# A change to a kernel

A Trainium2 kernel in raw Bass. Each change is traced through the code before it is run; then its result is given, and at the end why.

## The inputs

From the reference program:

~~~python
kernel_name = 'mk_decoder_preln_d1_seqx_r4_1f12a7'
~~~

The reference program's inputs, by name, type and shape:

~~~text
x: float32 [4, 1024, 256]
ctx_1024: float32 [4, 77, 256]
itok_BxS_1_4095: int32 [4, 1024]
L0_attn_in_proj_w: float32 [1024, 256]
L0_attn_conv_w: float32 [512, 1, 4]
L0_attn_x_proj_w: float32 [96, 512]
L0_attn_dt_proj_w: float32 [512, 64]
L0_attn_dt_proj_b: float32 [512]
L0_attn_A_log: float32 [512, 16]
L0_attn_D: float32 [512]
L0_attn_out_proj_w: float32 [256, 512]
L0_xattn_Wq: float32 [256, 256]
L0_xattn_bq: float32 [256]
L0_xattn_Wk: float32 [256, 256]
L0_xattn_bk: float32 [256]
L0_xattn_Wv: float32 [256, 256]
L0_xattn_bv: float32 [256]
L0_xattn_Wo: float32 [256, 256]
L0_xattn_bo: float32 [256]
L0_ffn_gate_w: float32 [8, 256]
L0_ffn_gate_up_w: float32 [8, 2048, 256]
L0_ffn_down_w: float32 [8, 256, 1024]
~~~

## The kernel

This version passes the check below. Parts that the changes do not touch are left out, as marked.

~~~python
import numpy as np
import concourse.bass as bass
from concourse import mybir
from collections import namedtuple
from contextlib import ExitStack
F32, BF16, I32, U32 = mybir.dt.float32, mybir.dt.bfloat16, mybir.dt.int32, mybir.dt.uint32
ACT = mybir.ActivationFunctionType
ALU = mybir.AluOpType
AXX = mybir.AxisListType.X
P = 128
BANK = 512
EPS = 1e-5
EXP_LIMIT = 30.0
EXP_LN = "natural_log_exp_and_others"
SILU = "silu_and_others"
PAIRS, SINGLES = 31, 9
STEPS = PAIRS + SINGLES
# ... lines 18 to 21 left out
NSLOTS = 8 * 4096 + 2 * P * 40
# ... lines 23 to 91 left out
Parts = namedtuple("Parts", "load_constants keep_chunks pool_program act_program dve_program pe_program first last")
def mamba_phase(nc, place, ident, x, in_w, conv_w, xproj_w, dtproj_w, dtproj_b, a_log, d_vec, out_w, ident_c, c_rows_dram, x1, attention):
    NB, T, DM = x.shape
    ED, KC = conv_w.shape
    N = a_log.shape[1]
    R = dtproj_w.shape[0]
    KD = DM // P
    KE = ED // P
    CT = BANK
    TI = CT // P
    HALVES = T // CT
    NCH = NB * HALVES
    STEPS = N * KE
    TOTAL = NCH * STEPS
    ONE_ROW, C0, B0 = R, R + 32, R + 32 + N
    A_RING, BXT, HC = 6, 3, 4
    AHEAD, LAG = 4, 5
    TAIL = KC - 1
    G = 4
    NG = N // G
    xv = x.rearrange("b (c i p) d -> (b c) p i d", p=P, i=TI)
    x1v = x1.rearrange("b (c i p) d -> (b c) p i d", p=P, i=TI)
    with ExitStack() as ctx:
        def sem(name):
            return ctx.enter_context(nc.semaphore(name))
        w_in = place("m_w_in", [P, KD, 2 * ED])
        w_x = place("m_w_x", [P, KE, P])
        w_dt = place("m_w_dt", [R + 1, ED])
        w_out = place("m_w_out", [P, KE, DM])
        wconv = place("m_wconv", [P, KE, KC])
        negA = place("m_negA", [P, KE, N])
        dvec = place("m_dvec", [P, KE])
        diag = place("m_diag", [P, KE, P])
        xd_bias = place("m_xd_bias", [P, 1])
        x_in = place("m_x_in", [P, TI, DM])
        x_res = place("m_x_res", [P, TI, DM])
        stats = place("m_stats", [P, TI, 6])
        mv = place("m_mv", [P, TI, 2])
        rstd = place("m_rstd", [P, TI])
        nmean = place("m_nmean", [P, TI])
        xnT = place("m_xnT", [P, KD, CT])
        xc = place("m_xc", [P, KE, CT])
        tail = place("m_tail", [P, KE, TAIL])
        tail_sum = place("m_tail_sum", [P, KE, TAIL])
        tail_tmp = place("m_tail_tmp", [P, KE, TAIL])
        xd_rows = place("m_xd_rows", [P, CT])
        bT = place("m_bT", [P, 2, TI, N])
        delta = [place(f"m_delta{n}", [P, KE, CT]) for n in range(2)]
        uT = [place(f"m_uT{n}", [P, TI, ED]) for n in range(2)]
        zT = [place(f"m_zT{n}", [P, TI, ED]) for n in range(2)]
        ygT = place("m_ygT", [P, KE, CT])
        u = place("m_u", [P, KE, CT])
        bxT = place("m_bxT", [P, BXT, TI, ED])
        a_ring = place("m_a_ring", [P, A_RING, CT])
        h_ring = place("m_h_ring", [P, 2, KE, CT])
        hc_ring = place("m_hc_ring", [P, HC, 2, CT])
        carry = place("m_carry", [P, N, KE])
        c_bc = place("m_c_bc", [P, N, CT])
        ps = ctx.enter_context(nc.psum_tensor("m_ps", [P, 8, BANK], F32))
        parts = attention(sem, ident, ps)
        Y, BX, J = 0, 4, 6
        x_loaded, w_in_loaded, consts = sem("m_x_loaded"), sem("m_w_in_loaded"), sem("m_consts")
        res_loaded, x1_stored = sem("m_res_loaded"), sem("m_x1_stored")
        blank, blanked, diag_ready = sem("m_blank"), sem("m_blanked"), sem("m_diag_ready")
        negA_ready = sem("m_negA_ready")
        ln_step, log_done, rstd_ready, xn_ready = sem("m_ln_step"), sem("m_log_done"), sem("m_rstd_ready"), sem("m_xn_ready")
        xt_done, in_done, z_done = sem("m_xt_done"), sem("m_in_done"), sem("m_z_done")
        yt_done, xp_done, bt_done = sem("m_yt_done"), sem("m_xp_done"), sem("m_bt_done")
        dt_done, ut_done, out_done = sem("m_dt_done"), sem("m_ut_done"), sem("m_out_done")
        emptied = [sem("m_emptied0"), sem("m_emptied1")]
        conv_step, tail_step, tail_added = sem("m_conv_step"), sem("m_tail_step"), sem("m_tail_added")
# ... lines 163 to 168 stand in the diff
        d_done, gated = sem("m_d_done"), sem("m_gated")
        N_CONST = 16 * 9
        LN = 2 * TI + 2
        bank_of = {"XT": (0, 1), "IN": (0, 1, 0, 1), "YT": (0, 0, 0, 0), "Z": (1, 0, 1, 0), "XP": (1,), "BT": (0,),
                   "DT": (1, 0, 1, 0), "UT": (1, 0, 1, 0), "OUT": (1, 0)}
        LN_AT = (51, 52, 53, 54)
        AGGR_AT = 60
        EPS_AT = 60
        RSTD_AT = 62
        APPLY_AT = 63
# ... lines 179 to 181 left out
        CONV_AT = (8, 9, 10, 11, 13, 14, 15, 16, 17, 18, 19, 20, 21, 23, 23, 24)
        D_AT = (7, 11, 15, 19)
        YT_AT = (21, 22, 23, 24)
        SILU_AT = 25
        Z_AT = (25, 26, 59, 61)
        XP_AT = 27
# ... lines 188 to 192 left out
        XT_OUT_AT = (2, 2)
# ... lines 194 to 199 left out
        BOUND_AT = (34, 35, 39, 40)
        DT_OUT_AT = (37, 38, 42, 43)
        EXP_AT = (35, 36, 40, 41)
        LN1_AT = (36, 37, 41, 42)
        fill_at = {"XT": XT_AT, "IN": IN_AT, "YT": YT_AT, "Z": Z_AT, "XP": (XP_AT,), "BT": (BT_AT,), "DT": DT_AT,
                   "UT": UT_AT, "OUT": OUT_AT}
# ... lines 206 to 227 stand in the diff
                attend(g)
        block = ctx.enter_context(nc.Block())
        @block.sync
        def _(sp):
            sp.dma_start(x_in[:], xv[0]).then_inc(x_loaded, 16)
            sp.dma_start(ident[:], ident_c).then_inc(w_in_loaded, 16)
            sp.dma_start(w_in[:], in_w.rearrange("(c p) e -> p c e", p=P)).then_inc(w_in_loaded, 16)
            xw = xproj_w.rearrange("(c p) f -> p c f", p=P)
            for dst, src in [(wconv[:], conv_w.rearrange("(c p) k -> p c k", p=P)),
                             (w_x[:, :, 0:R], xw[:, :, 0:R]),
                             (w_x[:, :, C0:C0 + N], xw[:, :, R + N:R + 2 * N]),
                             (w_x[:, :, B0:B0 + N], xw[:, :, R:R + N]),
                             (w_dt[0:R, :], dtproj_w), (w_dt[R:R + 1, :], dtproj_b),
                             (negA[:], a_log.rearrange("(c p) n -> p c n", p=P)), (dvec[:], d_vec),
                             (w_out[:], out_w.rearrange("(c p) d -> p c d", p=P))]:
                sp.dma_start(dst, src).then_inc(consts, 16)
            def c_rows(h):
                return c_rows_dram[(h + 1) // HALVES, :, ((h + 1) % HALVES) * CT:((h + 1) % HALVES + 1) * CT]
            def load_c(h, g):
                if h >= 0:
                    sp.wait_ge(hc_done, (STEPS * h + (g + 1) * G * KE) // 2)
                src = c_rows(h)[g * G:(g + 1) * G, :]
                sp.dma_start(c_bc[:, g * G:(g + 1) * G, :],
                             src.unsqueeze(0).to_broadcast([P, G, CT])).then_inc(cb_loaded[g], 16)
            for h in range(-1, NCH + 1):
                has_p, has_e = h + 1 < NCH, h - 1 >= 0
                if h + 2 < NCH:
                    sp.wait_ge(xt_done, KD * (h + 2))
                    sp.dma_start(x_in[:], xv[h + 2]).then_inc(x_loaded, 16)
                if h == NCH - 1:
                    sp.wait_ge(z_done, TI * NCH)
                    sp.wait_ge(ut_done, KE * NCH)
                    sp.wait_ge(dt_done, KE * NCH)
                    sp.wait_ge(a_ready, STEPS * (NCH - 1))
                    sp.wait_ge(bxT_ready, STEPS * (NCH - 1))
# ... lines 263 to 268 left out
                if has_p:
                    wait_emptied(sp, "XP", h + 1)
                    sp.dma_start(c_rows(h), xd_rows[C0:C0 + N, :]).then_inc(c_stored, 16)
                    sp.wait_ge(c_stored, 16 * (h + 2))
# ... lines 273 to 278 left out
                if has_p:
                    load_c(h, NG - 1)
            sp.wait_ge(x1_stored, 16 * NCH)
            parts.keep_chunks(sp)
        @block.gpsimd
        def _(pool):
            p = nc.gpsimd
            p.memset(w_x[:, :, R:C0], 0.0).then_inc(blank, 1)
            p.memset(xd_bias[:], 0.0).then_inc(blank, 1)
            pool.wait_ge(blank, 2)
            p.memset(xd_bias[ONE_ROW:ONE_ROW + 1, :], 1.0).then_inc(blanked, 1)
            pool.wait_ge(blanked, 1)
            def tail_sums(c):
                n = 5 * (c // HALVES)
                def w(k, width):
                    return wconv[:, :, k:k + 1].to_broadcast([P, KE, width])
                wait_emptied(pool, "IN", c - 1, KE - 1)
                wait_emptied(pool, "IN", c - 1, KE - 2)
                p.tensor_tensor(tail_sum[:], tail[:], w(0, TAIL), ALU.mult).then_inc(tail_step, 1)
                for k in range(1, TAIL):
                    some = TAIL - k
                    if k > 1:
                        pool.wait_ge(tail_step, n + 2 * k - 1)
                    p.tensor_tensor(tail_tmp[:, :, 0:some], tail[:, :, k:TAIL], w(k, some), ALU.mult).then_inc(tail_step, 1)
                    pool.wait_ge(tail_step, n + 2 * k)
                    p.tensor_tensor(tail_sum[:, :, 0:some], tail_sum[:, :, 0:some], tail_tmp[:, :, 0:some],
                                    ALU.add).then_inc(tail_step, 1)
            def pair(k):
                s = 2 * k
                c, n, e = s // STEPS, s % STEPS // KE, s % KE
                if e == 0 and n % G == 0:
                    pool.wait_ge(cb_loaded[n // G], 16 * (c + 1))
                pool.wait_ge(scan_done, s + 2)
                if c % HALVES == 0 and e + 2 == KE:
                    p.tensor_copy(carry[:, n, :], h_ring[:, n % 2, :, CT - 1]).then_inc(carried, 1)
                if k >= HC:
# ... lines 315 to 333 stand in the diff
                        pool.wait_ge(tail_step, 5 * (c // HALVES) + 5)
                        wait_emptied(pool, "IN", c, KE - 1)
                        wait_emptied(pool, "IN", c, KE - 2)
# ... lines 337 to 344 stand in the diff
        @block.scalar
        def _(act):
            a = nc.scalar
            def emptying(kind, c, i, done, count, out, **kw):
                act.wait_ge(done, count)
                empties(a.activation(out, kw.pop("src", bank(kind, c, i)), kw.pop("func", ACT.Copy), **kw), kind, c, i)
            def a_step(k):
                c, n, e = k // STEPS, k % STEPS // KE, k % KE
                if n == 0:
                    wait_emptied(act, "DT", c, e)
                if k >= A_RING:
                    act.wait_ge(scan_done, k - A_RING + 1)
                a.activation(a_ring[:, k % A_RING, :], delta[c % 2][:, e, :], ACT.Exp,
                             scale=negA[:, e, n:n + 1]).then_inc(a_ready, 1)
            def scale_u(k):
                c, n, i = k // STEPS, k % STEPS // KE, k % KE
                row = k // KE
                if n == 0 and i == 0:
                    wait_emptied(act, "UT", c, KE - 1)
                    wait_emptied(act, "UT", c, KE - 2)
                    wait_emptied(act, "BT", c)
                if i == 0 and row >= BXT:
                    act.wait_ge(bx_done, KE * (row - BXT) + KE)
                a.activation(bxT[:, row % BXT, i, :], uT[c % 2][:, i, :], ACT.Copy,
                             scale=bT[:, c % 2, i, n:n + 1]).then_inc(bxT_ready, 1)
            def softplus_exp(c, e):
                act.wait_ge(bounded, KE * c + e + 1)
                a.activation(delta[c % 2][:, e, :], delta[c % 2][:, e, :], ACT.Exp).then_inc(exp_done, 1)
# ... lines 373 to 436 stand in the diff
                        if s == LN1_AT[e]:
                            softplus_ln(c, e)
                    for e in range(KE):
# ... lines 440 to 447 stand in the diff
        def _(dve):
            v = nc.vector
            def scan(k):
                c, n, e = k // STEPS, k % STEPS // KE, k % KE
                row = k // KE
                dve.wait_ge(a_ready, k + 1)
                dve.wait_ge(bx_done, k + 1)
                if k >= 2 * KE:
                    dve.wait_ge(hc_done, (k - 2 * KE) // 2 + 1)
                    gone = row - 2
                    if e == 0 and gone // N % HALVES == 0:
                        dve.wait_ge(carried, gone // (N * HALVES) * N + gone % N + 1)
                initial = carry[:, n, e:e + 1] if c % HALVES else 0.0
                if c % HALVES and e == 0:
# ... lines 462 to 512 stand in the diff
                                conv(c, e, k)
                    for i in range(TI):
                        if s == Z_OUT_AT[i]:
                            dve.wait_ge(z_done, TI * c + i + 1)
                            if i == 0 and c >= 2:
                                dve.wait_ge(yt_done, KE * (c - 1))
# ... lines 519 to 533 stand in the diff
                            dve.wait_ge(out_done, 2 * (h - 1) + i + 1)
                            dve.wait_ge(res_loaded, 16 * h)
                            r = x_res[:, 2 * i:2 * i + 2, :]
                            empties(v.tensor_tensor(r, bank("OUT", h - 1, i).rearrange("p (i d) -> p i d", d=DM), r,
                                                    ALU.add), "OUT", h - 1, i)
            slots(slot, parts.dve_program(dve))
        @block.tensor
# ... lines 541 to 547 stand in the diff
                for i in range(TI):
                    last = t.transpose(out[:, i * P:(i + 1) * P], src(i), ident[:])
                last.then_inc(done, 1)
            def bx(k):
                row, e = k // KE, k % KE
                if e == 0:
# ... lines 554 to 556 left out
                turned(ps[:, BX + k % 2, :], lambda i: bxT[:, row % BXT, i, e * P:(e + 1) * P], bx_done)
            def y(k):
                c, n, e = k // STEPS, k % STEPS // KE, k % KE
                pe.wait_ge(hc_done, k // 2 + 1)
                for i in range(TI):
                    if n == 0 and e == 0 and c > 0:
                        pe.wait_ge(gated, TI * (c - 1) + i + 1)
                    last = t.matmul(ps[:, Y + i, e * P:(e + 1) * P], hc_ring[:, k // 2 % HC, e % 2, i * P:(i + 1) * P],
                                    ident[:], is_transpose=True, start=(n == 0 and e == 0), stop=(n == N - 1),
                                    skip_group_check=True)
                last.then_inc(y_done, 1)
            def d_term(c, e):
                if c == 0 and e == 0:
                    pe.wait_ge(diag_ready, KE)
                for i in range(TI):
# ... lines 572 to 579 stand in the diff
                    base = STEPS * h
                    if s < LAG:
                        if base + s - LAG >= 0:
                            y(base + s - LAG)
                    elif s in (7, 8):
                        y(base + 2 * s - 14)
                        y(base + 2 * s - 13)
                    elif s > 8:
                        y(base + s - LAG)
                if has_s:
                    for e in range(KE):
# ... lines 591 to 614 stand in the diff
                            if e == 0:
                                pe.wait_ge(gated, TI * h)
                            turned(begin("YT", h - 1, e), lambda j: zT[(h - 1) % 2][:, j, e * P:(e + 1) * P], yt_done)
                if has_p:
# ... lines 619 to 647 stand in the diff
                            if s == OUT_AT[i // 2] + 2 * (i % 2) + k // 2:
                                if i == 0 and k == 0:
                                    wait_emptied(pe, "YT", h - 1, KE - 1)
                                if i % 2 == 0 and k == 0:
                                    begin("OUT", h - 1, i // 2)
                                last = t.matmul(bank("OUT", h - 1, i // 2)[:, i % 2 * DM:(i % 2 + 1) * DM],
                                                ygT[:, k, i * P:(i + 1) * P], w_out[:, k, :], start=(k == 0),
                                                stop=(k == KE - 1))
                                if i % 2 == 1 and k == KE - 1:
                                    last.then_inc(out_done, 1)
            pe.wait_ge(w_in_loaded, 32)
            turn = parts.pe_program(pe)
            def attend(g):
                if g == ATTEND_AT[0, 6][0]:
                    pe.wait_ge(scan_done, TOTAL)
                if g == -1:
                    pe.wait_ge(gated, TI * NCH)
                if g == 0:
                    for n in range(2):
                        pe.wait_ge(emptied[n], fills[n])
                turn(g)
            slots(slot, attend)
def attention_parts(nc, place, weights, sem, ident, ps, experts, x1, ctx_t, pos, wq, wk, wv, wo, bq, bk, bv, bo, head_mask_c, v_mask_c,
                    inv_freq_c, gate_w, rank_c, route_c, rec_c, blank_c, steps_c, x2, xn2, spare, slots, tables):
    NBR, T, DM = x1.shape
    M = ctx_t.shape[1] // NBR
    NH, HD, E = 16, 16, gate_w.shape[1]
    HP = NH // 2
    KD = DM // P
    CH = BANK
    TI = CH // P
    NC = NBR * T // CH
    CB = T // CH
    HM = HP // 2 * M
# ... lines 682 to 684 left out
    REP = 3
# ... lines 686 to 695 left out
    TOTAL = HT * NC
    HALVES = 2 * NC
    FIRST = -2 * HT
# ... lines 699 to 703 left out
    X_RING = 5
# ... lines 705 to 718 left out
    xn, xnT = place("t_xn", [P, TI, DM]), place("t_xnT", [P, KD, CH])
# ... lines 720 to 727 left out
    lg, cand, where, both, upto = (place(f"t_{n}", [P, E, TI]) for n in ("lg", "cand", "where", "both", "upto"))
# ... lines 729 to 739 left out
    S_BANK, J_BANK, O_BANK, T_BANK = 0, 4, 5, 6
    angle_consts, k_consts, consts = sem("t_angle_consts"), sem("t_k_consts"), sem("t_consts")
# ... lines 742 to 744 left out
    x_loaded = sem("t_x_loaded")
    ln1, log1, rstd1_ready, xn_ready = sem("t_ln1"), sem("t_log1"), sem("t_rstd1_ready"), sem("t_xn_ready")
    ln2, log2, rstd2_ready, xn2_ready = sem("t_ln2"), sem("t_log2"), sem("t_rstd2_ready"), sem("t_xn2_ready")
    nmr2_ready = sem("t_nmr2_ready")
    xt_done, q_done, qt_done = sem("t_xt_done"), sem("t_q_done"), sem("t_qt_done")
    out_done, nt_done, lg_done = sem("t_out_done"), sem("t_nt_done"), sem("t_lg_done")
    emptied = sem("t_emptied")
# ... lines 752 to 758 left out
    blanked, zeroed, tabled = sem("t_blanked"), sem("t_zeroed"), sem("t_tabled")
    x2_stored, xn2_kept = sem("t_x2_stored"), sem("t_xn2_kept")
    V_FILLS = NBR * UNITS // 2
    N_ANGLE, N_K, N_CONST = 16 * 2, 16 * (3 + REP * KD), 16 * 12
    LN, ROPE = 2 * TI + 1, 6
# ... lines 764 to 769 left out
    nth = {job: n for n, job in enumerate(job for g in range(FIRST, TOTAL) for job in jobs(g))}
    C5, C6, C7 = NC - 3, NC - 2, NC - 1
    nth["RK", C5, 0] = len(nth)
    def wait_emptied(eng, kind, c, i=0):
        eng.wait_ge(emptied, nth[kind, c, i] + 1)
# ... lines 775 to 801 left out
    def late_bank(kind, c, i=0):
        return ps[:, (J_BANK, T_BANK + 1)[LATE[kind, c, i][0]], :]
    def wait_late(eng, kind, c, i=0):
        b, n = LATE[kind, c, i]
        eng.wait_ge(late[b], n + 1)
    def late_emptied(ins, kind, c, i=0):
        ins.then_inc(late[LATE[kind, c, i][0]], 1)
# ... lines 809 to 812 left out
    def load_x(sp, c):
        if c:
            sp.wait_ge(x_loaded, 16 * c)
        sp.dma_start(xa[c % X_RING][:], x1c[c]).then_inc(x_loaded, 16)
    def load_constants(sp):
        load_x(sp, 0)
        for loaded, pairs in (
# ... lines 820 to 832 left out
            for dst, src in pairs:
                sp.dma_start(dst, src).then_inc(loaded, 16)
# ... lines 835 to 895 left out
    def pool_program(pool):
# ... lines 897 to 905 left out
        def normalise(g):
            pool.wait_ge(recip_done, g + 1)
            tt(probs_of(g), probs_of(g), rtotal[:, g % 2, :].unsqueeze(2).to_broadcast([P, HP, M]),
               ALU.mult).then_inc(norm_done, 1)
        def half(t, n):
            return t[:].rearrange("p i (h d) -> p i h d", d=HD)[:, :, :, n * HD // 2:(n + 1) * HD // 2]
        def rope(c, k):
# ... lines 913 to 922 left out
            ins = (lambda: tt(rope_a[:], half(q_in, 0), table(cos_t), ALU.mult),
# ... lines 924 to 988 left out
    def act_program(act):
        a = nc.scalar
        def root(rstd, chain, log, c, ready):
            act.wait_ge(chain, LN * c + LN)
            a.activation(rstd[:], rstd[:], ACT.Ln).then_inc(log, 1)
            act.wait_ge(log, c + 1)
            a.activation(rstd[:], rstd[:], ACT.Exp, scale=-0.5).then_inc(ready, 1)
        def apply(c, out, nmr, rstd, nmr_ready, ready):
            act.wait_ge(nmr_ready, c + 1)
            for i in range(TI):
                a.activation(out[:, i, :], xa[c % X_RING][:, i, :], ACT.Identity, bias=nmr[:, i:i + 1],
                             scale=rstd[:, i:i + 1]).then_inc(ready, 1)
        def exps(g):
# ... lines 1002 to 1005 left out
            src, dst = scores_of(g), probs_of(g)
# ... lines 1007 to 1010 left out
        def turned(h, u):
            k, n = UNITS * h + u, ROWS[u]
            act.wait_ge(tr_done, k + 1)
            if k >= T_RING:
                act.wait_ge(pv_done, k - T_RING + 1)
            a.activation(pT[0:n, k % T_RING, :], ps[0:n, T_BANK + k % 2, :], ACT.Copy).then_inc(tr_evac, 1)
# ... lines 1017 to 1148 left out
        def measure(c, i, st, chain):
            v.bn_stats(st[:, i, :], xa[c % X_RING][:, i, :]).then_inc(chain, 1)
        def spread(c, st, mv, rstd, chain):
            for i in range(TI):
                dve.wait_ge(chain, LN * c + i + 1)
                v.bn_aggr(mv[:, i, :], st[:, i, :]).then_inc(chain, 1)
            dve.wait_ge(chain, LN * c + 2 * TI)
            v.tensor_scalar(rstd[:], mv[:, :, 1], EPS, None, ALU.add).then_inc(chain, 1)
# ... lines 1157 to 1178 left out
        done = [0]
# ... lines 1180 to 1449 left out
        def turned(src, done, bank=job_bank):
            for i in range(TI):
                last = t.transpose(bank[:, i * P:(i + 1) * P], src(i), ident[:])
            last.then_inc(done, 1)
        def projected(i, src, w, done, bank=job_bank):
# ... lines 1455 to 1530 left out
        def late_job(kind, c, i=0):
# ... lines 1532 to 1617 left out
def expert_weights(place, sem, tables, slots, gate_up_w, down_w):
    E, D, F2 = gate_up_w.shape
    KD, KF = D // P, F2 // 2 // P
# ... lines 1621 to 1642 left out
def experts_parts(nc, place, sem, ident, weights, xn2, tables, out, ps, gu_at, y_at, x_at, tabled, exp_done, o_evac, late_j,
# ... lines 1644 to 1646 left out
    _, E, KF, D = w2.shape
    F = KF * P
    KD = D // P
    X_RING = 4
# ... lines 1651 to 1662 left out
    x_loaded = [sem(f"e_x_loaded{i}") for i in range(X_RING)]
# ... lines 1664 to 1715 left out
        def turn_x(s):
            n = len(tiles_of(s)) * P
            act.wait_ge(x_turned, s + 1)
            nc.scalar.activation(xT[:, s % 2, :, 0:n], x_bank(s)[:, 0:KD * n].rearrange("p (c t) -> p c t", c=KD),
                                 ACT.Copy).then_inc(xT_ready, 1)
# ... lines 1721 to 1762 left out
        def turn_x(s):
            n = len(tiles_of(s))
            pe.wait_ge(x_loaded[s % X_RING], 16 * loads_of[s])
            if s == 0:
                pe.wait_ge(emptied, jobs_done)
            if s == 1:
                pe.wait_ge(tr_evac, units * halves)
            if s:
                pe.wait_ge(xT_ready, s)
            for c in range(KD):
                for i in range(n):
                    last = t.transpose(x_bank(s)[:, (c * n + i) * P:(c * n + i + 1) * P],
                                       xg[:, s % X_RING, i, c * P:(c + 1) * P], ident[:])
            last.then_inc(x_turned, 1)
# ... lines 1777 to 1823 left out
def decoder_layer(nc, a, out):
    NB, T, DM = a["x"].shape
    N = a["a_log"].shape[1]
    NTOK = NB * T
    E, F2 = a["gate_up_w"].shape[0], a["gate_up_w"].shape[2]
    NT = NTOK // P
    c_rows = nc.dram_tensor("c_rows", (NB, N, T), F32).ap()
# ... lines 1831 to 1834 left out
    with ExitStack() as ctx:
        tables = ctx.enter_context(nc.sbuf_tensor("tables", [1, 3, STEPS], I32))
        start = -(-nc.sbuf_base // 32) * 32
        ctx.enter_context(nc.sbuf_tensor("arena", [P, ARENA], F32))
        def place(name, shape, dt=F32):
            return nc.alloc_sbuf_tensor_at(name, shape, dt, offset=start + 4 * MAP[name])
        def sem(name):
            return ctx.enter_context(nc.semaphore(name))
        ident = place("m_ident", [P, P])
# ... lines 1844 to 1853 left out
def kernel(**inputs):
# ... lines 1855 to 1857 left out
    B, T, D = i["x"].shape
    ED, _, KC = i["L0_attn_conv_w"].shape
    N = i["L0_attn_A_log"].shape[1]
    E = i["L0_ffn_gate_w"].shape[0]
    HD = 16
    NTOK = B * T
# ... lines 1864 to 1867 left out
    M = i["ctx_1024"].shape[1]
    G = -(-(P // HD) * M // P)
# ... lines 1870 to 1874 left out
        ident=np.eye(P, dtype=f32),
# ... lines 1876 to 1884 left out
        blank=np.stack([NTOK + np.arange(NSLOTS) % P, np.zeros(NSLOTS)], 1).astype(f32).reshape(P, -1),
# ... lines 1886 to 1898 left out
~~~

## The check

Each version is built for the chip and then run in the instruction-level simulator with its race detector on. The run must end, and the outputs must be finite and agree with the reference within bounds. A version can fail by a data race, a semaphore race, a deadlock, NaN or inf, wrong values, a read of memory that it has not written, or a refusal by the build. The simulator fills memory that was never written with NaN and refuses most reads of bytes that still belong to an earlier tile. The race detector takes semaphore waits and drains, with what follows from them, as order. Queue order serves between TensorE's matmuls and transposes, except in the row-tile case below; on another engine it does not order a compute instruction's write after an earlier compute instruction's read, whatever the distance. It also counts as data races, when nothing orders them, two engines on one PSUM bank and 32-partition quadrant, reads included; two matmuls from different row tiles of one tiling mode into one bank and quadrant; and two Pool instructions in which different Q7 cores both read or both write the same 16 partitions, the cores being counted from each operand's start partition. A wait on an engine's compute instruction covers its earlier compute instructions. Most reads of SBUF or PSUM bytes last written under another tensor's name are refused, padding included.

## Change 1, to the kernel above

~~~diff
--- before.py
+++ after.py
@@ -163,6 +163,7 @@
         silu_done, z_silu = sem("m_silu_done"), sem("m_z_silu")
         c_stored = sem("m_c_stored")
         cb_loaded = [sem(f"m_cb_loaded{g}") for g in range(NG)]
+        tapped = sem("m_tapped")
         bounded, exp_done, ln_done, u_done = sem("m_bounded"), sem("m_exp_done"), sem("m_ln_done"), sem("m_u_done")
         a_ready, bxT_ready, bx_done = sem("m_a_ready"), sem("m_bxT_ready"), sem("m_bx_done")
         scan_done, hc_done, y_done, carried = sem("m_scan_done"), sem("m_hc_done"), sem("m_y_done"), sem("m_carried")
@@ -206,22 +207,28 @@
         order = sorted(((kind, i) for kind, at in fill_at.items() for i in range(len(at))),
                        key=lambda f: fill_at[f[0]][f[1]])
         nth, fills = {}, [0, 0]
-        for h in range(-1, NCH + 1):
+        for h in range(0, NCH + 1):
             for kind, i in order:
                 c = h - 1 if kind in ("YT", "OUT") else h + 1
                 if 0 <= c < NCH:
                     nth[kind, c, i] = fills[bank_of[kind][i]]
                     fills[bank_of[kind][i]] += 1
+        first_bank = {"XT": (J, J + 1), "IN": (Y, Y + 1, Y + 2, Y + 3), "Z": (J, J + 1, BX, BX + 1), "XP": (Y,),
+                      "BT": (Y + 1,), "DT": (J, J + 1, BX, BX + 1), "UT": (Y + 2, Y + 3, Y, Y + 1)}
+        first_emptied = {kind: sem(f"m_first_{kind.lower()}") for kind in first_bank}
         def bank(kind, c, i=0):
-            return ps[:, J + bank_of[kind][i], :]
+            return ps[:, J + bank_of[kind][i] if c or kind not in first_bank else first_bank[kind][i], :]
         def wait_emptied(eng, kind, c, i=0):
-            eng.wait_ge(emptied[bank_of[kind][i]], nth[kind, c, i] + 1)
+            if c == 0 and kind in first_bank:
+                eng.wait_ge(first_emptied[kind], i + 1)
+            else:
+                eng.wait_ge(emptied[bank_of[kind][i]], nth[kind, c, i] + 1)
         def empties(ins, kind, c, i=0):
-            ins.then_inc(emptied[bank_of[kind][i]], 1)
+            ins.then_inc(first_emptied[kind] if c == 0 and kind in first_bank else emptied[bank_of[kind][i]], 1)
         def slots(body, attend):
             for h in range(-2, NCH + 1):
                 for s in range(STEPS):
-                    body(h, s, STEPS * h + s, 0 <= h + 1 < NCH, 0 <= h < NCH, h - 1 >= 0)
+                    body(h, s, STEPS * h + s, 0 < h + 1 < NCH, 0 <= h < NCH, h - 1 >= 0)
                     for g in ATTEND_AT.get((h - NCH, s), ()):
                         attend(g)
             for g in range(0, parts.last):
@@ -315,19 +322,29 @@
                     pool.wait_ge(y_done, 2 * (k - HC) + 2)
                 p.tensor_tensor(hc_ring[:, k % HC, :, :], h_ring[:, n % 2, e:e + 2, :],
                                 c_bc[:, n, :].unsqueeze(1).to_broadcast([P, 2, CT]), ALU.mult).then_inc(hc_done, 1)
+            def normalise(c):
+                pool.wait_ge(rstd_ready, c + 1)
+                for i in range(TI):
+                    p.tensor_scalar(x_in[:, i, :], x_in[:, i, :], nmean[:, i:i + 1], rstd[:, i:i + 1],
+                                    ALU.add, ALU.mult).then_inc(xn_ready, 1)
+            def delta_x(c, e):
+                wait_emptied(pool, "DT", c, e)
+                p.tensor_tensor(u[:, e, :], delta[c % 2][:, e, :], xc[:, e, :], ALU.mult).then_inc(u_done, 1)
+            def opening():
+                pool.wait_ge(consts, N_CONST)
+                for e in range(KE):
+                    p.tensor_tensor(diag[:, e, :], ident[:], dvec[:, e:e + 1].to_broadcast([P, P]),
+                                    ALU.mult).then_inc(diag_ready, 1)
+                normalise(1)
+                for e in range(KE):
+                    delta_x(0, e)
             def slot(h, s, at, has_p, has_s, has_e):
                 c = h + 1
-                if s == APPLY_AT and h + 2 < NCH:
-                    pool.wait_ge(rstd_ready, h + 3)
-                    for i in range(TI):
-                        p.tensor_scalar(x_in[:, i, :], x_in[:, i, :], nmean[:, i:i + 1], rstd[:, i:i + 1],
-                                        ALU.add, ALU.mult).then_inc(xn_ready, 1)
+                if h == -1 and s == 0:
+                    opening()
+                if s == APPLY_AT and h != -1 and h + 2 < NCH:
+                    normalise(h + 2)
                 if has_p:
-                    if c == 0 and s == 0:
-                        pool.wait_ge(consts, N_CONST)
-                        for e in range(KE):
-                            p.tensor_tensor(diag[:, e, :], ident[:], dvec[:, e:e + 1].to_broadcast([P, P]),
-                                            ALU.mult).then_inc(diag_ready, 1)
                     if s == 0 and c % HALVES:
                         tail_sums(c)
                     if s == SILU_AT and c % HALVES:
@@ -337,8 +354,7 @@
                         p.tensor_tensor(xc[:, :, 0:TAIL], xc[:, :, 0:TAIL], tail_sum[:], ALU.add).then_inc(tail_added, 1)
                     for e in range(KE):
                         if s == U_AT[e]:
-                            wait_emptied(pool, "DT", c, e)
-                            p.tensor_tensor(u[:, e, :], delta[c % 2][:, e, :], xc[:, e, :], ALU.mult).then_inc(u_done, 1)
+                            delta_x(c, e)
                 if has_s and s % 2 == 1:
                     pair(at // 2)
             slots(slot, parts.pool_program(pool))
@@ -373,64 +389,98 @@
             def softplus_ln(c, e):
                 act.wait_ge(exp_done, KE * c + e + 1)
                 a.activation(delta[c % 2][:, e, :], delta[c % 2][:, e, :], ACT.Ln, bias=1.0).then_inc(ln_done, 1)
+            def root(c):
+                act.wait_ge(ln_step, LN * c + LN)
+                a.activation(rstd[:], rstd[:], ACT.Ln).then_inc(log_done, 1)
+                act.wait_ge(log_done, c + 1)
+                a.activation(rstd[:], rstd[:], ACT.Exp, scale=-0.5).then_inc(rstd_ready, 1)
+            def x_proj_out(c):
+                emptying("XP", c, 0, xp_done, c + 1, xd_rows[:], func=ACT.Identity, bias=xd_bias[:])
+            def b_out(c):
+                emptying("BT", c, 0, bt_done, c + 1, bT[:, c % 2, :, :],
+                         src=bank("BT", c).rearrange("p (i f) -> p i f", f=P)[:, :, B0:B0 + N])
+            def u_out(c, e):
+                emptying("UT", c, e, ut_done, KE * c + e + 1, uT[c % 2][:, :, e * P:(e + 1) * P],
+                         src=bank("UT", c, e).rearrange("p (i f) -> p i f", f=P))
+            def opening():
+                def silu(e):
+                    wait_emptied(act, "IN", 0, e)
+                    a.activation(xc[:, e, :], xc[:, e, :], ACT.Silu).then_inc(silu_done, 1)
+                def tap(e):
+                    act.wait_ge(in_done, e + 1)
+                    a.activation(xc[:, e, :], bank("IN", 0, e), ACT.Copy,
+                                 scale=wconv[:, e, TAIL:TAIL + 1]).then_inc(tapped, 1)
+                def gate(i):
+                    emptying("Z", 0, i, z_done, i + 1, zT[0][:, i, :], func=ACT.Silu)
+                for i in range(KD):
+                    emptying("XT", 0, i, xt_done, i + 1, xnT[:, i, :])
+                act.wait_ge(consts, N_CONST)
+                a.activation(negA[:], negA[:], ACT.Exp).then_inc(negA_ready, 1)
+                act.wait_ge(negA_ready, 1)
+                a.activation(negA[:], negA[:], ACT.Copy, scale=-1.0).then_inc(negA_ready, 1)
+                act.wait_ge(negA_ready, 2)
+                a.preload_act_table_set(SILU)
+                for e in range(KE):
+                    tap(e)
+                silu(0)
+                gate(0)
+                silu(1)
+                gate(1)
+                silu(2)
+                gate(2)
+                silu(3)
+                act.wait_ge(blanked, 1)
+                x_proj_out(0)
+                gate(3)
+                a.preload_act_table_set(EXP_LN)
+                b_out(0)
+                root(1)
+                for e in range(KE):
+                    softplus_exp(0, e)
+                    softplus_ln(0, e)
+                for e in range(KE):
+                    u_out(0, e)
             def slot(h, s, at, has_p, has_s, has_e):
+                if h == -1 and s == 0:
+                    opening()
                 if 0 <= at + AHEAD < TOTAL:
                     a_step(at + AHEAD)
                 if 0 <= at + AHEAD + KE < TOTAL:
                     scale_u(at + AHEAD + KE)
                 c = h + 1
-                if s == RSTD_AT and h + 2 < NCH:
-                    act.wait_ge(ln_step, LN * (h + 2) + LN)
-                    a.activation(rstd[:], rstd[:], ACT.Ln).then_inc(log_done, 1)
-                    act.wait_ge(log_done, h + 3)
-                    a.activation(rstd[:], rstd[:], ACT.Exp, scale=-0.5).then_inc(rstd_ready, 1)
+                if s == RSTD_AT and h != -1 and h + 2 < NCH:
+                    root(h + 2)
                 if has_p:
                     for i in range(KD):
                         if s == XT_OUT_AT[i]:
                             act.wait_ge(z_done, TI * c)
                             emptying("XT", c, i, xt_done, KD * c + i + 1, xnT[:, i, :])
-                    if c == 0 and s == XT_OUT_AT[1]:
-                        act.wait_ge(consts, N_CONST)
-                        a.activation(negA[:], negA[:], ACT.Exp).then_inc(negA_ready, 1)
-                        act.wait_ge(negA_ready, 1)
-                        a.activation(negA[:], negA[:], ACT.Copy, scale=-1.0).then_inc(negA_ready, 1)
-                        act.wait_ge(negA_ready, 2)
-                        a.preload_act_table_set(SILU)
-                    if c == 0:
-                        for e in range(KE):
-                            if s == CONV_AT[KC * e + KC - 1] + 1:
-                                wait_emptied(act, "IN", c, e)
-                                a.activation(xc[:, e, :], xc[:, e, :], ACT.Silu).then_inc(silu_done, 1)
                 if has_e:
                     for i in range(KE):
                         if s == YT_OUT_AT[i]:
                             if i == 0 and h >= 2:
                                 act.wait_ge(out_done, 2 * (h - 1))
                             emptying("YT", h - 1, i, yt_done, KE * (h - 1) + i + 1, ygT[:, i, :])
-                if s == SILU_AT and (has_p or has_s):
-                    if c and has_p:
+                if s == SILU_AT and h >= 0 and (has_p or has_s):
+                    if has_p:
                         if c % HALVES:
                             act.wait_ge(tail_added, c // HALVES + 1)
                         else:
                             wait_emptied(act, "IN", c, KE - 1)
                             wait_emptied(act, "IN", c, KE - 2)
                         a.activation(xc[:], xc[:], ACT.Silu).then_inc(silu_done, 1)
-                    if has_s:
+                    if has_s and h:
                         for i in (TI - 2, TI - 1):
                             wait_emptied(act, "Z", h, i)
                         a.activation(zT[h % 2][:, :, :], zT[h % 2][:, :, :], ACT.Silu).then_inc(z_silu, 1)
                     a.preload_act_table_set(EXP_LN)
                 if has_p:
                     if s == XP_OUT_AT:
-                        if c == 0:
-                            act.wait_ge(blanked, 1)
-                        else:
-                            act.wait_ge(c_stored, 16 * c)
-                            act.wait_ge(dt_done, KE * c)
-                        emptying("XP", c, 0, xp_done, c + 1, xd_rows[:], func=ACT.Identity, bias=xd_bias[:])
+                        act.wait_ge(c_stored, 16 * c)
+                        act.wait_ge(dt_done, KE * c)
+                        x_proj_out(c)
                     if s == BT_OUT_AT:
-                        emptying("BT", c, 0, bt_done, c + 1, bT[:, c % 2, :, :],
-                                 src=bank("BT", c).rearrange("p (i f) -> p i f", f=P)[:, :, B0:B0 + N])
+                        b_out(c)
                     for e in range(KE):
                         if s == EXP_AT[e]:
                             softplus_exp(c, e)
@@ -440,8 +490,7 @@
                         if s == UT_OUT_AT[e]:
                             if e == 0 and c >= 2:
                                 act.wait_ge(bxT_ready, STEPS * (c - 1))
-                            emptying("UT", c, e, ut_done, KE * c + e + 1, uT[c % 2][:, :, e * P:(e + 1) * P],
-                                     src=bank("UT", c, e).rearrange("p (i f) -> p i f", f=P))
+                            u_out(c, e)
             a.preload_act_table_set(EXP_LN)
             slots(slot, parts.act_program(act))
         @block.vector
@@ -462,51 +511,89 @@
                     dve.wait_ge(carried, c // HALVES * N + n + 1)
                 v.tensor_tensor_scan(h_ring[:, n % 2, e, :], a_ring[:, k % A_RING, :], ps[:, BX + k % 2, :], initial,
                                      ALU.mult, ALU.add).then_inc(scan_done, 1)
+            def keep_tail(c, e):
+                v.tensor_copy(tail[:, e, :], bank("IN", c, e)[:, CT - TAIL:CT])
             def conv(c, e, k):
-                done = TAIL * (KE * c + e)
+                done = TAIL * (KE * c + e) - KE if c else (TAIL - 1) * e - 1
                 src, tap = bank("IN", c, e), TAIL - k
                 if k == 0:
                     dve.wait_ge(in_done, KE * c + e + 1)
-                    if c:
-                        dve.wait_ge(d_done, KE * (c - 1) + e + 1)
+                    dve.wait_ge(d_done, KE * (c - 1) + e + 1)
                     v.tensor_scalar(xc[:, e, :], src, wconv[:, e, tap:tap + 1], None, ALU.mult).then_inc(conv_step, 1)
                     if c % HALVES == 0:
-                        v.tensor_copy(tail[:, e, :], src[:, CT - TAIL:CT])
+                        keep_tail(c, e)
                     return
-                dve.wait_ge(conv_step, done + k)
+                if c == 0 and k == 1:
+                    dve.wait_ge(tapped, e + 1)
+                else:
+                    dve.wait_ge(conv_step, done + k)
                 ins = v.scalar_tensor_tensor(out=xc[:, e, k:CT], in0=src[:, 0:CT - k], scalar=wconv[:, e, tap:tap + 1],
                                              in1=xc[:, e, k:CT], op0=ALU.mult, op1=ALU.add)
                 if k < TAIL:
                     ins.then_inc(conv_step, 1)
                 else:
                     empties(ins, "IN", c, e)
+            def measure(c, i):
+                dve.wait_ge(x_loaded, 16 * (c + 1))
+                v.bn_stats(stats[:, i, :], x_in[:, i, :]).then_inc(ln_step, 1)
+            def aggregate(c):
+                for i in range(TI):
+                    dve.wait_ge(ln_step, LN * c + i + 1)
+                    v.bn_aggr(mv[:, i, :], stats[:, i, :]).then_inc(ln_step, 1)
+            def spread(c):
+                dve.wait_ge(ln_step, LN * c + 2 * TI)
+                if c:
+                    dve.wait_ge(xn_ready, TI * c)
+                v.tensor_scalar(rstd[:], mv[:, :, 1], EPS, None, ALU.add).then_inc(ln_step, 1)
+                v.tensor_scalar(nmean[:], mv[:, :, 0], -1.0, None, ALU.mult).then_inc(ln_step, 1)
+            def bound(c, e):
+                dve.wait_ge(dt_done, KE * c + e + 1)
+                if c >= 2:
+                    dve.wait_ge(a_ready, STEPS * (c - 1))
+                v.tensor_scalar(delta[c % 2][:, e, :], bank("DT", c, e), EXP_LIMIT, None, ALU.min).then_inc(bounded, 1)
+            def delta_out(c, e):
+                dve.wait_ge(ln_done, KE * c + e + 1)
+                empties(v.tensor_tensor(delta[c % 2][:, e, :], bank("DT", c, e), delta[c % 2][:, e, :], ALU.max),
+                        "DT", c, e)
+            def opening():
+                dve.wait_ge(consts, N_CONST)
+                for e in range(KE):
+                    dve.wait_ge(in_done, e + 1)
+                    keep_tail(0, e)
+                    for k in range(1, KC):
+                        conv(0, e, k)
+                for i in range(TI):
+                    measure(1, i)
+                aggregate(1)
+                spread(1)
+                for e in range(KE):
+                    bound(0, e)
+                for e in range(KE):
+                    delta_out(0, e)
             def slot(h, s, at, has_p, has_s, has_e):
                 if has_s:
                     scan(at)
+                if h == -1 and s == 0:
+                    opening()
                 c = h + 1
-                if h + 2 < NCH:
-                    n = LN * (h + 2)
+                if h != -1 and h + 2 < NCH:
                     for i in range(TI):
                         if s == LN_AT[i]:
-                            dve.wait_ge(x_loaded, 16 * (h + 3))
-                            v.bn_stats(stats[:, i, :], x_in[:, i, :]).then_inc(ln_step, 1)
+                            measure(h + 2, i)
                     if s == AGGR_AT:
-                        for i in range(TI):
-                            dve.wait_ge(ln_step, n + i + 1)
-                            v.bn_aggr(mv[:, i, :], stats[:, i, :]).then_inc(ln_step, 1)
+                        aggregate(h + 2)
                     if s == EPS_AT:
-                        dve.wait_ge(ln_step, n + 2 * TI)
-                        v.tensor_scalar(rstd[:], mv[:, :, 1], EPS, None, ALU.add).then_inc(ln_step, 1)
-                        v.tensor_scalar(nmean[:], mv[:, :, 0], -1.0, None, ALU.mult).then_inc(ln_step, 1)
+                        spread(h + 2)
                 if has_e and s in GATE_AT:
                     dve.wait_ge(y_done, STEPS * h)
-                    dve.wait_ge(z_silu, h)
+                    if h == 1:
+                        wait_emptied(dve, "Z", 0, TI - 1)
+                    else:
+                        dve.wait_ge(z_silu, h - 1)
                     for i in (0, 1) if s == GATE_AT[0] else (2, 3):
                         z = zT[(h - 1) % 2][:, i, :]
                         v.tensor_tensor(z, ps[:, Y + i, :], z, ALU.mult).then_inc(gated, 1)
                 if has_p:
-                    if c == 0 and s == 0:
-                        dve.wait_ge(consts, N_CONST)
                     for e in range(KE):
                         for k in range(KC):
                             if s == CONV_AT[KC * e + k]:
@@ -519,15 +606,9 @@
                             empties(v.tensor_copy(zT[c % 2][:, i, :], bank("Z", c, i)), "Z", c, i)
                     for e in range(KE):
                         if s == BOUND_AT[e]:
-                            dve.wait_ge(dt_done, KE * c + e + 1)
-                            if c >= 2:
-                                dve.wait_ge(a_ready, STEPS * (c - 1))
-                            v.tensor_scalar(delta[c % 2][:, e, :], bank("DT", c, e), EXP_LIMIT, None,
-                                            ALU.min).then_inc(bounded, 1)
+                            bound(c, e)
                         if s == DT_OUT_AT[e]:
-                            dve.wait_ge(ln_done, KE * c + e + 1)
-                            empties(v.tensor_tensor(delta[c % 2][:, e, :], bank("DT", c, e), delta[c % 2][:, e, :],
-                                                    ALU.max), "DT", c, e)
+                            delta_out(c, e)
                 if has_e:
                     for i in range(2):
                         if s == OUT_OUT_AT[i]:
@@ -541,7 +622,7 @@
         def _(pe):
             t = nc.tensor
             def begin(kind, c, i=0):
-                if nth[kind, c, i]:
+                if (kind, c, i) in nth and nth[kind, c, i]:
                     pe.wait_ge(emptied[bank_of[kind][i]], nth[kind, c, i])
                 return bank(kind, c, i)
             def turned(out, src, done):
@@ -572,8 +653,72 @@
                     last = t.matmul(ps[:, Y + i, e * P:(e + 1) * P], xc[:, e, i * P:(i + 1) * P], diag[:, e, :],
                                     start=False, stop=False, skip_group_check=True)
                 last.then_inc(d_done, 1)
+            def turn_x(c, i):
+                pe.wait_ge(xn_ready, TI * c + TI)
+                turned(begin("XT", c, i), lambda j: x_in[:, j, i * P:(i + 1) * P], xt_done)
+            def project_x(c, e, k):
+                if e == 0 and k == 0:
+                    wait_emptied(pe, "XT", c, 0)
+                    wait_emptied(pe, "XT", c, 1)
+                out = begin("IN", c, e) if k == 0 else bank("IN", c, e)
+                last = t.matmul(out, w_in[:, k, e * P:(e + 1) * P], xnT[:, k, :], start=(k == 0), stop=(k == KD - 1))
+                if k == KD - 1:
+                    last.then_inc(in_done, 1)
+            def project_z(c, i, k):
+                out = begin("Z", c, i) if k == 0 else bank("Z", c, i)
+                last = t.matmul(out, xnT[:, k, i * P:(i + 1) * P], w_in[:, k, ED:2 * ED], start=(k == 0),
+                                stop=(k == KD - 1))
+                if k == KD - 1:
+                    last.then_inc(z_done, 1)
+            def project_xc(c, k):
+                if c == 0 and k == 0:
+                    pe.wait_ge(consts, N_CONST)
+                    pe.wait_ge(blank, 1)
+                pe.wait_ge(silu_done, k + 1 if c == 0 else KE + c)
+                if k == 0:
+                    begin("XP", c)
+                last = t.matmul(bank("XP", c), w_x[:, k, :], xc[:, k, :], start=(k == 0), stop=(k == KE - 1))
+                if k == KE - 1:
+                    last.then_inc(xp_done, 1)
+            def turn_b(c):
+                wait_emptied(pe, "XP", c)
+                turned(begin("BT", c), lambda j: xd_rows[:, j * P:(j + 1) * P], bt_done)
+            def project_dt(c, e):
+                t.matmul(begin("DT", c, e), w_dt[:, e * P:(e + 1) * P], xd_rows[0:R + 1, :], start=True,
+                         stop=True).then_inc(dt_done, 1)
+            def turn_u(c, e):
+                pe.wait_ge(u_done, KE * c + e + 1)
+                turned(begin("UT", c, e), lambda j: u[:, e, j * P:(j + 1) * P], ut_done)
+            def opening():
+                def gate(i):
+                    for k in range(KD):
+                        project_z(0, i, k)
+                for i in range(KD):
+                    turn_x(0, i)
+                for e in range(KE):
+                    for k in range(KD):
+                        project_x(0, e, k)
+                gate(0)
+                gate(1)
+                project_xc(0, 0)
+                project_xc(0, 1)
+                gate(2)
+                project_xc(0, 2)
+                gate(3)
+                project_xc(0, 3)
+                wait_emptied(pe, "XP", 0)
+                for e in range(KE):
+                    if e == KE - 1:
+                        wait_emptied(pe, "Z", 0, e)
+                    project_dt(0, e)
+                turn_b(0)
+                wait_emptied(pe, "BT", 0)
+                for e in range(KE):
+                    turn_u(0, e)
             def slot(h, s, at, has_p, has_s, has_e):
                 c = h + 1
+                if h == -1 and s == 0:
+                    opening()
                 if 0 <= at + 1 < TOTAL:
                     bx(at + 1)
                 if has_s or (h == NCH and s < LAG):
@@ -591,24 +736,13 @@
                         if s == D_AT[e]:
                             d_term(h, e)
                 if has_p:
-                    if c == 0 and s == XP_AT:
-                        pe.wait_ge(consts, N_CONST)
-                        pe.wait_ge(blank, 1)
                     for i in range(KD):
                         if s == XT_AT[i]:
-                            pe.wait_ge(xn_ready, TI * c + TI)
-                            turned(begin("XT", c, i), lambda j: x_in[:, j, i * P:(i + 1) * P], xt_done)
+                            turn_x(c, i)
                     for e in range(KE):
                         for k in range(KD):
                             if s == IN_AT[e] + k:
-                                if e == 0 and k == 0:
-                                    wait_emptied(pe, "XT", c, 0)
-                                    wait_emptied(pe, "XT", c, 1)
-                                out = begin("IN", c, e) if k == 0 else bank("IN", c, e)
-                                last = t.matmul(out, w_in[:, k, e * P:(e + 1) * P], xnT[:, k, :], start=(k == 0),
-                                                stop=(k == KD - 1))
-                                if k == KD - 1:
-                                    last.then_inc(in_done, 1)
+                                project_x(c, e, k)
                 if has_e:
                     for e in range(KE):
                         if s == YT_AT[e]:
@@ -619,29 +753,17 @@
                     for i in range(TI):
                         for k in range(KD):
                             if s == Z_AT[i] + k:
-                                out = begin("Z", c, i) if k == 0 else bank("Z", c, i)
-                                last = t.matmul(out, xnT[:, k, i * P:(i + 1) * P], w_in[:, k, ED:2 * ED], start=(k == 0),
-                                                stop=(k == KD - 1))
-                                if k == KD - 1:
-                                    last.then_inc(z_done, 1)
+                                project_z(c, i, k)
                     for k in range(KE):
                         if s == XP_AT + k:
-                            pe.wait_ge(silu_done, k + 1 if c == 0 else KE + c)
-                            if k == 0:
-                                begin("XP", c)
-                            last = t.matmul(bank("XP", c), w_x[:, k, :], xc[:, k, :], start=(k == 0), stop=(k == KE - 1))
-                            if k == KE - 1:
-                                last.then_inc(xp_done, 1)
+                            project_xc(c, k)
                     if s == BT_AT:
-                        wait_emptied(pe, "XP", c)
-                        turned(begin("BT", c), lambda j: xd_rows[:, j * P:(j + 1) * P], bt_done)
+                        turn_b(c)
                     for e in range(KE):
                         if s == DT_AT[e]:
-                            t.matmul(begin("DT", c, e), w_dt[:, e * P:(e + 1) * P], xd_rows[0:R + 1, :], start=True,
-                                     stop=True).then_inc(dt_done, 1)
+                            project_dt(c, e)
                         if s == UT_AT[e]:
-                            pe.wait_ge(u_done, KE * c + e + 1)
-                            turned(begin("UT", c, e), lambda j: u[:, e, j * P:(j + 1) * P], ut_done)
+                            turn_u(c, e)
                 if has_e:
                     for i in range(TI):
                         for k in range(KE):
~~~

### Trace

1. Hunks in order.
- 163: new semaphore `tapped`.
- 206: `nth`/`fills` are counted from h=0. `first_bank` gives chunk 0 its own banks (XT 6,7; IN 0-3; Z 6,7,4,5; XP 0; BT 1; DT 6,7,4,5; UT 2,3,0,1), each kind with a `first_emptied` semaphore. `has_p` is now false at h=-1.
- 315/337: Pool gets `normalise`, `delta_x`, `opening` (diag, x_in, u).
- 373/440: ACT gets `root`, output helpers and `opening`, with `tap(e)` reading the IN banks. The zT gating is split by h.
- 462/519: DVE gets `keep_tail`, a new conv count, `measure`/`aggregate`/`spread`/`bound`/`delta_out` and `opening`. The gate wait becomes `h - 1`.
- 541/572/591/619: PE helpers, `opening`, and `begin` guarded by `in nth`.

2. Bank counts. With h starting at 0, YT/OUT have c=-1 at h=0 and are skipped, and the other kinds start at c=1. So `emptied` counts only fills that increment it, because `empties` sends c=0 of the first kinds to `first_emptied`. YT and OUT of chunk 0 are absent from `first_bank` and enter at h=1. The final wait `emptied[n], fills[n]` agrees with this.

3. PE reuse of banks in the opening. Z0 and Z1 go into banks 6 and 7 after `wait_emptied(pe, "XT", c, 0)` and `1`. XP goes into bank 0 after `silu_done` 1, and silu(0) waits for first IN at 1, which is DVE's last tap. ACT's own tap(0) is earlier on ACT. DT0, DT1 and DT2 (banks 6, 7, 4) follow the XP wait, and ACT runs gate(0..2) before `x_proj_out(0)`. DT3 (bank 5) has `wait_emptied(pe, "Z", 0, e)`, value 4. BT (bank 1) is covered by silu_done 2. UT0 and UT1 (banks 2, 3) are covered by silu_done 3 and 4, UT2 (bank 0) by the XP wait, and UT3 (bank 1) by the BT wait. PE's reuse is closed line by line.

4. Does h=0 meet leftovers? bx(0) writes bank 4, which DVE read for DT2. PE's `turn_u(0,3)` waited for u_done 4, and Pool reached that only through DT emptied 4. The same wait covers XT(1) in banks 6 and 7. y(0) in banks 0-3 waits for hc_done 1, which follows scan, bx and bxT_ready, after ACT's UT reads. This is ordered.

5. Conv counts. Chunk 0 gives two increments per e (k=1 and k=2), 8 in all. For c=0, done = 2e-1, so k=2 waits 2e+1 and k=3 waits 2e+2, each the exact previous increment. For c=1, e=0, done = 12-4 = 8, k=0 raises it to 9, and k=1 waits 9. For c=1, e=3, done = 17 and k=1 waits 18. Correct.

6. Who may read an IN bank at once? For c=0 the k=0 tap moved to ACT:
`act.wait_ge(in_done, e + 1)` then `a.activation(xc[:, e, :], bank("IN", 0, e), ACT.Copy, ...).then_inc(tapped, 1)`.
DVE runs: `dve.wait_ge(in_done, e + 1)`, `keep_tail(0, e)`, then conv k=1, which waits `tapped, e + 1`.
The conv taps therefore follow ACT. `keep_tail` does not: it is `v.tensor_copy(tail[:, e, :], bank("IN", c, e)[:, CT - TAIL:CT])`, issued before the tapped wait and carrying no increment.
For e=0, DVE has waited for consts and in_done 1. ACT has waited for consts, negA_ready 2 and in_done 1. Both then read bank 0 on all 128 partitions, and neither waited for the other. Could ACT's silu or another wait put the copy first? ACT before tap(0) waits for nothing from DVE after `spread(0)`. Could DVE be behind tap(0)? Nothing before `keep_tail(0, 0)` waits on ACT work that late.

7. Middle and last trips. For e=1, DVE has passed tapped 1 through conv(0,0,1), while tap(1) is a later ACT instruction waiting only for in_done 2. `keep_tail(0,1)` on bank 1 is unordered with it. For e=3, taps run ahead of silu(0) on ACT, and DVE knows only tapped 3 when it copies from bank 3, so it is again unordered. The Trainium skill's PSUM page says two different engines in one bank and 32-partition quadrant collide even when both read, disjoint columns included. The check counts it as a data race. Previously DVE did both the k=0 tap and the tail copy.

8. Can anything stop the run earlier? SP loads x(1) on xt_done 2, and `measure(1)` then gets x_loaded 32. `spread(1)` waits for xn_ready 4, from normalise(0) during h=-2. `root(1)` waits ln_step 20, LN being 10. Pool's normalise(1) waits rstd_ready 2 and precedes delta_x. DVE's `bound` needs dt_done only, and `delta_out` needs ACT's ln_done. ACT's gate(2) waits z_done 3, which PE reaches after silu_done 2; x_proj_out follows PE's gate(3) and silu 4. No cycle.

9. xd_rows for chunk 1. DT now precedes BT on PE, so dt_done 4 no longer covers turn_b's read. ACT itself waited for bt_done 1 in `b_out(0)`, so that write is ordered.

10. The gate counts. z_silu is first raised at h=1. At h=2 the gate waits for 1, and at h=1 it waits for first Z 4, with all four chunk-0 rows already through Silu. This holds.

11. Weighing. Most of the rearrangement holds. The pair `keep_tail(0, e)` and `tap(e)` touches one PSUM bank from DVE and ACT with no wait between them, on every schedule and for all four e, and early in the run. No hang, uninitialised read or illegal operand was found before it. The forecast is that the race detector reports a PSUM bank conflict in the opening.

Verdict before the run: it fails with a data race (chance of passing: 4 in 100).

### Result

The version failed with a data race.

~~~text
PsumBankConflict: PSUM bank conflict (core 0): Activation READ(m_ps) and the earlier DVE READ(m_ps) both use PSUM bank 0, partitions 0-31, and nothing orders them: the earlier instruction is DVE instruction #11 and engine Activation is only synchronized with DVE instructions through #10.
Prior Instruction I-7897 : DVE TensorCopy wait:S[m_in_done]>=1 out=[dt.float32@m_tail_73_set:[[12, 128], [1, 3]]] in=[dt.float32@m_ps_set+509:[[4096, 128], [1, 3]]] 
Current Instruction I-4074 : ACT Activation wait:S[m_in_done]>=1 out=[dt.float32@m_xc_72_set:[[2048, 128], [1, 512]]] in=[dt.float32@m_ps_set:[[4096, 128], [1, 512]], 0, dt.float32@m_wconv_60_set+3:[[16, 128], [1, 1]], 0] func=ActivationFunctionType.Copy  update:S[m_tapped]++1
~~~

## Trying a fix

Step 6 found this fault: DVE #11, I-7897, is `keep_tail(0, 0)`, and I-4074 is `tap(0)`, both reading bank 0. Every `keep_tail(0, e)` must follow ACT's read; moving its wait to `tapped` orders all four and also implies `in_done`, without holding ACT back.

~~~diff
--- before.py
+++ after.py
@@ -559,5 +559,5 @@
                 dve.wait_ge(consts, N_CONST)
                 for e in range(KE):
-                    dve.wait_ge(in_done, e + 1)
+                    dve.wait_ge(tapped, e + 1)
                     keep_tail(0, e)
                     for k in range(1, KC):
~~~

`tap(e)` itself waits for `in_done` at e + 1, so count e + 1 of `tapped` orders both PE's fill and ACT's read before the tail copy and the later taps. All four `tap(e)` calls precede `silu(0)` and wait for nothing that DVE does in its opening, so no cycle arises; no count changes. The remaining risk is a second fault in the bank handover to the steady trips, which steps 3 to 5 and 10 make unlikely. Chance of passing: 87 in 100.

The patched version passed the check.

The pass confirms that no conflict is left in the simulator; the patched version was not run on a chip. It cures the fault: each tail copy now follows ACT's read of the same bank. The chance for the copy to start before or beside `tap(e)` is given up, and the `tapped` wait in `conv(0, e, 1)` is now redundant. Making the copies on ACT, ahead of each tap, would be another place to mend; that was not run.

## Why change 1 failed

The rule is in the check's text and the Trainium skill's PSUM page: two engines on one bank and quadrant, with nothing that orders their accesses, conflict even with both reading.

On a chip the run would be harmed when the reads overlap: the page measured ScalarE-read against VectorE-read as an error with mostly wrong read data. This kernel was not run on a chip.

In the kernel before the change, DVE did both the k=0 tap and the tail copy, so no second engine was there.

The trace in hindsight. The forecast was right. Step 6 decided it, by seeing that `keep_tail` comes before the `tapped` wait and that both readers wait for `in_done` and neither for the other. Its remark that ACT knows nothing of DVE after `spread(0)` fits the message's "through #10". Step 7 extends the pair to the other banks, and the code bears it out, though the message reports only bank 0. The pass of the patched version settles, for the simulator, the doubts that steps 2 to 5 and 8 to 10 closed: bank reuse, conv counts, the absence of a cycle, `xd_rows` and the gate waits.

To carry over. When one of several reads of a PSUM bank moves to another engine, check that every read left behind, small copies included, is ordered against the moved one by a wait, direct or through other engines. A shared wait on the producing matmul does not order two readers.
